# A change to a kernel

A Trainium2 kernel in raw Bass. Each change is traced through the code before it is run; then its result is given, and at the end why.

## The inputs

The reference program's inputs, by name, type and shape:

~~~text
dense_ctx: float32 [1024, 16]
ids: int32 [1024, 24]
tbl_0: float32 [1000, 16]
tbl_1: float32 [125000, 16]
tbl_2: float32 [125000, 16]
tbl_3: float32 [1250, 16]
tbl_4: float32 [1000, 16]
tbl_5: float32 [12500, 16]
tbl_6: float32 [1250, 16]
tbl_7: float32 [12500, 16]
tbl_8: float32 [1000, 16]
tbl_9: float32 [1250, 16]
tbl_10: float32 [1000, 16]
tbl_11: float32 [1250, 16]
tbl_12: float32 [12500, 16]
tbl_13: float32 [1250, 16]
tbl_14: float32 [1000, 16]
tbl_15: float32 [1250, 16]
tbl_16: float32 [1250, 16]
tbl_17: float32 [12500, 16]
tbl_18: float32 [1000, 16]
tbl_19: float32 [125000, 16]
tbl_20: float32 [125000, 16]
tbl_21: float32 [125000, 16]
tbl_22: float32 [1250, 16]
tbl_23: float32 [125000, 16]
W_top1: float32 [208, 512]
b_top1: float32 [512]
W_top2: float32 [512, 256]
b_top2: float32 [256]
W_top3: float32 [256, 1]
L0_rec_W0: float32 [576, 64]
L0_rec_W1: float32 [1536, 64]
L0_rec_W2: float32 [1536, 64]
~~~

## The kernel

This version passes the check below. Lines that stand in the diff are not repeated here, as marked.

~~~python
from contextlib import ExitStack
import numpy as np
import concourse.bass as bass
from concourse import mybir
F32 = mybir.dt.float32
BF16 = mybir.dt.bfloat16
I32 = mybir.dt.int32
ALU = mybir.AluOpType
ACT = mybir.ActivationFunctionType
AX_X = mybir.AxisListType.X
P = 128
B, F, D = 1024, 24, 16
H = 64
TILES = B // P
COLS = D * P
BLK = 512
HALF = 2 * BLK
PARTS = 3
FP = PARTS * F
N1 = 512
N2 = 256
JS = F // 2 + 1
J_CHUNK = P // F
# ... lines 24 to 69 stand in the diff
MLP_OUTS = [(layer, g, m) for layer, g in ((0, 0), (0, 1), (1, 0), (0, 2), (1, 1), (2, 0), (1, 2), (2, 1), (2, 2))
            for m in range(MLP_M[layer])]
GK = 4
GROUPS = P // 8
NC = L2_CHUNKS + 1
def build_tower(nc, ids, tables, w0a, w0b, w1, w2, wt1a, wt1b, bt1, wt2, bt2, wt3, dense_t, sel_in,
                mask_in, ident_in, out):
    with ExitStack() as ctx:
        def sb(name, shape, dt=F32):
            return ctx.enter_context(nc.sbuf_tensor(name, shape, dt))
        def sem(name):
            return ctx.enter_context(nc.semaphore(name))
        sel = sb("sel", [FP, SEL_COLS], BF16)
        mask = sb("mask", [P, 8])
        ident = sb("ident", [P, P])
        ident_b = sb("ident_b", [P, P], BF16)
        w0_a = sb("w0_a", [COMMON_ROWS, L1_CHUNKS, H])
        w0_b = sb("w0_b", [COMMON_ROWS, L1_CHUNKS, H])
        w0 = sb("w0", [COMMON_ROWS, L1_CHUNKS, H])
        w1_sb = sb("w1_sb", [P, L2_CHUNKS, H])
        w2_sb = sb("w2_sb", [P, L2_CHUNKS, H])
        wt1a_sb = sb("wt1a_sb", [P, N1])
        wt1b_sb = sb("wt1b_sb", [H + D, N1])
        wt2_sb = sb("wt2_sb", [P, N1 // P, N2])
        wt3_sb = sb("wt3_sb", [P, N2 // P])
        bt1_sb = sb("bt1_sb", [P, N1 // P])
        bt2_sb = sb("bt2_sb", [P, N2 // P])
        ids_sb = sb("ids_sb", [P, TILES, F], I32)
        emb = [sb(f"emb{s}", [P, F * D]) for s in range(2)]
        rest = sb("rest", [P, F * D])
# ... lines 100 to 107 stand in the diff
        x0diag = sb("x0diag", [P, GROUPS, 2, 8, NC])
        gram = sb("gram", [P, NC, P])
        z23 = sb("z23", [P, B])
        z1 = sb("z1", [P, 2 * TILES, BLK // D])
        zin_b = sb("zin_b", [H + D, B])
# ... lines 113 to 124 stand in the diff
        misc = ctx.enter_context(nc.psum_tensor("misc", [P, BLK], F32))
        xt_bank = [bank[0:FP, :].bitcast(BF16) for bank in (misc, acc1)]
        const_in = sem("const_in")
        mlp_in = sem("mlp_in")
        ids_in = sem("ids_in")
        const_done = sem("const_done")
        gathered = [sem(f"gathered{s}") for s in range(2)]
        split_step = sem("split_step")
        misc_ready = sem("misc_ready")
# ... lines 134 to 141 stand in the diff
        z1_done = sem("z1_done")
        x2_done = sem("x2_done")
        z1_copied = sem("z1_copied")
        mlp_ready = sem("mlp_ready")
        mlp_done = sem("mlp_done")
        stored = sem("stored")
        def item(i, n):
            return PRO + PER_STEP * i + n
        def plan(i):
            return MIDDLE if not isinstance(i, int) else FIRST if i == 0 else FINAL if i == TILES - 1 else MIDDLE
# ... lines 152 to 158 stand in the diff
            return list(plan(i).side.values()).index(("xt", 1))
        def has_next(i):
# ... lines 161 to 166 stand in the diff
            if not (isinstance(value, int) and value <= 0):
                eng.wait_ge(s, value)
        def cols(h, half):
            return slice((2 * h + half) * BLK, (2 * h + half + 1) * BLK)
        def group_cols(t, k):
            return t[:, k * P:(k + 1) * P]
        def steps(eng, body):
            body(0, 0)
            with eng.Fori(0, (TILES - 2) // 2) as turn:
# ... lines 176 to 188 stand in the diff
            eng.wait_ge(split_step, 4 * t + 2)
            eng.tensor_copy(parts[:, :, F:2 * F], r).then_inc(split_step, 1)
            eng.wait_ge(split_step, 4 * t + 3)
            eng.tensor_tensor(parts[:, :, 2 * F:3 * F], r, parts[:, :, F:2 * F], ALU.subtract)\
                .then_inc(split_step, 1)
        block = ctx.enter_context(nc.Block())
        @block.sync
        def _(sp):
            sp.dma_start(ids_sb[:, :, :], ids.rearrange("(t p) f -> p t f", p=P)).then_inc(ids_in, 16)
            for dst, src in ((sel, sel_in), (ident, ident_in), (mask, mask_in), (w0_a, w0a), (w0_b, w0b),
                             (w1_sb, w1), (w2_sb, w2)):
                sp.dma_start(dst[:], src).then_inc(const_in, 16)
# ... lines 201 to 221 stand in the diff
        @block.gpsimd
        def _(pool):
            def gather(t):
                e3 = emb[t % 2][:, :].rearrange("p (f d) -> p f d", f=F)
                if t >= 2:
                    pool.wait_ge(split_step, 4 * (t - 1))
                for f in range(F):
                    pool.indirect_dma_start(
                        out=e3[:, f, :], out_offset=None, in_=tables[f],
# ... lines 231 to 240 stand in the diff
            dve.tensor_tensor(w0[:, :, :], w0_a[:, :, :], w0_b[:, :, :], ALU.add).then_inc(const_done, 1)
            for k in range(GROUPS):
                last = dve.tensor_copy(x0diag[:, k, :, :, L2_CHUNKS],
# ... lines 244 to 252 stand in the diff
            def sum_x1(tile, h):
# ... lines 254 to 262 stand in the diff
                product(n, what, spread[n % 2], 0, n % PAIR_BUFS)
# ... lines 264 to 289 stand in the diff
            def copy(dst, src):
                return act.activation(dst, src, ACT.Copy)
            def take(number, what, slot, i):
                kind, r = what
                act.wait_ge(misc_ready, number + 1)
                if kind == "xt":
                    copy(x0parts[1 - slot][:, :].rearrange("p (k d r) -> p d k r", d=D, r=8)[:, r * 8:(r + 1) * 8],
                         xt_bank[r].rearrange("p (d k r) -> p d k r", d=8, r=8)).then_inc(misc_free, 1)
                elif kind == "x0t":
                    x0 = misc[:, 0:GROUPS * F].rearrange("p (k e c) -> p k e c", k=GROUPS, e=2)
                    for b in range(8):
                        last = act.activation(x0diag[:, :, :, b, 0:L2_CHUNKS], x0, ACT.Copy, scale=mask[:, b:b + 1])
                    last.then_inc(misc_free, 1)
                elif kind == "x2t":
                    copy(x2t[:, r * 8:(r + 1) * 8, :].rearrange("p (e k) h -> p k e h", e=2),
                         misc[:, :].rearrange("p (k e h) -> p k e h", k=4, e=2)).then_inc(misc_free, 1)
                elif kind == "z3":
                    at = (i - 1) * P
                    act.wait_ge(misc_free, number)
                    copy(z23[0:H, bass.ds(at, P)], gram[0:H, L2_CHUNKS, :])
                    for b in range(2):
                        last = copy(z23[H:P, bass.ds(at + b * (P // 2), P // 2)], misc[b * H:(b + 1) * H, 0:P // 2])
                    last.then_inc(misc_free, 1)
# ... lines 313 to 332 stand in the diff
            act.wait_ge(const_in, 16 * 7)
            copy(ident_b[:, :], ident[:, :]).then_inc(const_done, 1)
# ... lines 335 to 348 stand in the diff
                        take(rounds(i) + rnd, side[n], slot, i)
                        rnd += 1
                    if has_next(i):
# ... lines 352 to 369 stand in the diff
                    take(base + o, TAIL_ROUNDS[o], 0, TILES)
                at, n = MLP_COLS[g]
                act.wait_ge(mlp_ready, o + 1)
                if layer == 2:
                    for b in range(2):
                        last = copy(y[:, at + b * n // 2:at + (b + 1) * n // 2], bank(o)[b * H:b * H + 1, 0:n // 2])
                    last.then_inc(mlp_done, 1)
                else:
                    hidden, bias = ((h1, bt1_sb), (h2_rows, bt2_sb))[layer]
                    act.activation(hidden(m)[:, at:at + n], bank(o)[:, 0:n], ACT.Relu,
                                   bias=bias[:, m:m + 1]).then_inc(mlp_done, 1)
        @block.tensor
        def _(pe):
            def spread_x0(first, rows, src, h, ring):
                for half in range(2):
                    last = pe.matmul(spread[ring][0:rows, half * BLK:(half + 1) * BLK], sel[:, first:first + rows],
# ... lines 386 to 407 stand in the diff
                    pe.wait_ge(z1_done, 2 * i + 2)
                else:
                    after(pe, misc_free, number)
                if what[0] == "x2t":
                    pe.wait_ge(x2_done, 2 * i)
            def side_round(what, slot, i):
                kind, r = what
                if kind == "xt":
                    pe.wait_ge(split_step, 4 * (i + 1) + 4)
                    for d in range(8):
                        last = pe.transpose(xt_bank[r][:, d * P:(d + 1) * P], parts[:, r * 8 + d, :], ident_b[:, :])
                elif kind == "x0t":
                    for k in range(GROUPS):
                        last = pe.matmul(misc[:, k * F:(k + 1) * F], group_cols(x0parts[slot][:, :], k),
                                         sel[:, SEL_FIELDS:SEL_FIELDS + F], start=True, stop=True)
                elif kind == "x2t":
                    for k in range(4):
                        last = pe.transpose(misc[:, k * P:(k + 1) * P], group_cols(x2[:, r, :], k), ident[:, :])
                elif kind == "z3":
                    for c in range(L2_CHUNKS):
                        for b in range(2):
                            last = pe.matmul(misc[b * H:(b + 1) * H, 0:P // 2], w2_sb[:, c, :],
                                             gram[:, c, b * (P // 2):(b + 1) * (P // 2)],
                                             start=(c == 0), stop=(c == L2_CHUNKS - 1))
                else:
                    for k in range(GK):
                        for e in range(2):
                            last = pe.matmul(misc[e * H:(e + 1) * H, k * 8 * NC:(k + 1) * 8 * NC],
                                             x2t[:, r * GK + k, :], x0diag[:, r * GK + k, e, :, :],
                                             start=True, stop=True)
                last.then_inc(misc_ready, 1)
            pe.wait_ge(const_done, 3)
            side_round(("xt", 0), 1, -1)
            side_round(("xt", 1), 1, -1)
# ... lines 442 to 457 stand in the diff
                rnd = 0
                uses = plan(i).spreads
                for n, what in enumerate(items):
                    late = n in side and side[n][0] == "x2t"
                    if n in side:
                        if not has_last(i) and rnd == 0:
                            pe.wait_ge(z1_done, 2)
# ... lines 465 to 493 stand in the diff
            steps(pe, body)
            count = len(L2_ITEMS)
            for n in range(count - LAG, count):
                contract(item(TILES - 1, n), L2_ITEMS[n], TILES - 1, n % PAIR_BUFS)
            base = rounds(TILES - 1) + len(SIDE_LAST)
            pe.wait_ge(mlp_in, 16 * 7)
            pe.wait_ge(z1_copied, 2)
            for o, (layer, g, m) in enumerate(MLP_OUTS):
                if o < len(TAIL_ROUNDS):
                    side_waits(base + o, TAIL_ROUNDS[o], TILES)
                    side_round(TAIL_ROUNDS[o], 0, TILES)
                at, n = MLP_COLS[g]
                if layer == 0 and g == 2:
                    pe.wait_ge(misc_free, base + len(TAIL_ROUNDS))
                after(pe, mlp_done, o - 3)
                if layer > 0:
                    pe.wait_ge(mlp_done, MLP_OUTS.index((layer - 1, g, MLP_M[layer - 1] - 1)) + 1)
                if layer == 0:
                    pe.matmul(bank(o)[:, 0:n], wt1b_sb[:, m * P:(m + 1) * P], zin_b[:, at:at + n],
                              start=True, stop=False)
                    last = pe.matmul(bank(o)[:, 0:n], wt1a_sb[:, m * P:(m + 1) * P], z23[:, at:at + n],
                                     start=False, stop=True)
                elif layer == 1:
                    for k in range(N1 // P):
                        last = pe.matmul(bank(o)[:, 0:n], wt2_sb[:, k, m * P:(m + 1) * P], h1(k)[:, at:at + n],
                                         start=(k == 0), stop=(k == N1 // P - 1))
                else:
                    for k in range(N2 // P):
                        for b in range(2):
                            last = pe.matmul(bank(o)[b * H:b * H + 1, 0:n // 2], wt3_sb[:, k:k + 1],
                                             h2[:, k, at + b * n // 2:at + (b + 1) * n // 2],
                                             start=(k == 0), stop=(k == N2 // P - 1))
                last.then_inc(mlp_ready, 1)
def selectors():
    sel = np.zeros((PARTS, F, SEL_COLS), mybir.dt.np(BF16))
    for c in range(L1_CHUNKS):
        for m in range(L1_ROWS[c]):
# ... lines 531 to 536 stand in the diff
def layer1_rows(w):
    w = w.reshape(F, F, H)
    a = np.zeros((L1_CHUNKS, J_CHUNK, F, H), w.dtype)
    b = np.zeros((L1_CHUNKS, J_CHUNK, F, H), w.dtype)
    for j in range(JS):
        for f in range(F):
            g = (f + j) % F
            a[j // J_CHUNK, j % J_CHUNK, f] = w[f, g]
# ... lines 545 to 550 stand in the diff
    x = {k: np.asarray(v) for k, v in inputs.items()}
    w0a, w0b = layer1_rows(x["L0_rec_W0"])
    wt1 = x["W_top1"]
    group = np.arange(P)[:, None] % 8 == np.arange(8)[None, :]
    arrays = {
# ... lines 556 to 562 stand in the diff
        "bt1": x["b_top1"].reshape(N1 // P, P).T,
        "wt2": x["W_top2"].reshape(N1 // P, P, N2).transpose(1, 0, 2),
        "bt2": x["b_top2"].reshape(N2 // P, P).T,
        "wt3": x["W_top3"].reshape(N2 // P, P).T,
        "dense_t": x["dense_ctx"].T,
        "sel": selectors(),
        "mask": group.astype(np.float32),
        "ident": np.eye(P, dtype=np.float32),
    }
    for f in range(F):
        arrays[f"tbl_{f}"] = x[f"tbl_{f}"]
    arrays = {k: np.ascontiguousarray(v) for k, v in arrays.items()}
    nc = bacc.Bacc("TRN2", target_bir_lowering=False, num_devices=1)
    ap = {k: nc.dram_tensor(f"in_{k}", v.shape, mybir.dt.from_np(v.dtype), kind="ExternalInput").ap()
          for k, v in arrays.items()}
    out = nc.dram_tensor("out_y", (B, 1), F32, kind="ExternalOutput").ap()
    build_tower(nc, ap["ids"], [ap[f"tbl_{f}"] for f in range(F)], ap["w0a"], ap["w0b"], ap["w1"],
                ap["w2"], ap["wt1a"], ap["wt1b"], ap["bt1"], ap["wt2"], ap["bt2"], ap["wt3"], ap["dense_t"],
                ap["sel"], ap["mask"], ap["ident"], out)
    got = run_bass_kernel_spmd(nc, [{f"in_{k}": v for k, v in arrays.items()}], core_ids=[0])
    return got.results[0]["out_y"]
~~~

## The check

Each version is built for the chip and then run in the instruction-level simulator with its race detector on. The run must end, and the outputs must be finite and agree with the reference within bounds. A version can fail by a data race, a semaphore race, a deadlock, NaN or inf, wrong values, a read of memory that it has not written, or a refusal by the build. The simulator fills memory that was never written with NaN and refuses most reads of bytes that still belong to an earlier tile.

## Change 1, to the kernel above

~~~diff
--- before.py
+++ after.py
@@ -24,46 +24,56 @@
 L1_CHUNKS = -(-JS // J_CHUNK)
 L1_ROWS = [F * min(J_CHUNK, JS - J_CHUNK * c) for c in range(L1_CHUNKS)]
 COMMON_ROWS = J_CHUNK * F
-L2_CHUNKS = F // 2
+FIELD_GROUPS, FIELDS = 3, 8
+UNIT_GROUPS, UNITS = 4, 16
+L2_CHUNKS = FIELD_GROUPS * UNIT_GROUPS
 SEL_L1 = 0
 SEL_COMMON = SEL_L1 + L1_CHUNKS * COMMON_ROWS
-SEL_FIELDS = SEL_COMMON + COMMON_ROWS
+SEL_ROWS = SEL_COMMON + COMMON_ROWS
+SEL_FIELDS = SEL_ROWS + FIELD_GROUPS * P
 SEL_COLS = SEL_FIELDS + F
-L2_ITEMS = [("L2", c, h) for c in range(L2_CHUNKS) for h in range(2)]
-L1_ITEMS = [[("L1", c, h) for c in range(L1_CHUNKS)] for h in range(2)]
-L1_AT = [(10, 12, 13), (20, 22, 23)]
-def full_step():
-    places = {n: what for half, ns in zip(L1_ITEMS, L1_AT) for what, n in zip(half, ns)}
-    rest = iter(L2_ITEMS)
-    return [places[n] if n in places else next(rest) for n in range(len(L2_ITEMS) + len(places))]
-FULL = full_step()
-PER_STEP = len(FULL)
-FIRST_ITEMS = L1_ITEMS[0] + L1_ITEMS[1]
-PRO = len(FIRST_ITEMS)
+L2_ITEMS = [("L2", g, j, h) for h in range(2) for g in range(FIELD_GROUPS) for j in range(UNIT_GROUPS)]
+L1_ITEMS = [("L1", c, 0, h) for h in range(2) for c in range(L1_CHUNKS)]
+SETS = 2 * FIELD_GROUPS
 LAG = 3
 PAIR_BUFS = 6
-AHEAD = 1
-DMA_BUFS = 4
-assert L2_CHUNKS % DMA_BUFS == 0
-COMMON_AT = (6, 8)
-COMMON_AT_FIRST = (9, 10)
-SIDE = {3: ("xt", 0), 4: ("xt", 1), 6: ("x2t", 0), 9: ("x2t", 1), 11: ("gram", 0), 13: ("gram", 1),
-        15: ("gram", 2), 17: ("gram", 3), 19: ("x0t", 0), 23: ("z3", 0)}
-SIDE_FIRST = {6: ("xt", 0), 7: ("xt", 1), 23: ("x0t", 0)}
+PRO = len(L1_ITEMS)
+class Plan:
+    def __init__(self, l1_at=(), common_at=(), common_slot=(), side=(), split_at=None, place={}):
+        self.side, self.split_at, self.common_at = dict(side), split_at, common_at
+        rest = iter(L2_ITEMS)
+        places = dict(zip(l1_at, L1_ITEMS))
+        count = len(L2_ITEMS) + len(l1_at)
+        self.items = [places[n] if n in places else next(rest) for n in range(count)]
+        self.sets = [[n for n, w in enumerate(self.items) if w[0] == "L2" and (w[3], w[1]) == (k // 3, k % 3)]
+                     for k in range(SETS)]
+        self.l1_last = [max((n for n, w in enumerate(self.items) if w[0] == "L1" and w[3] == h), default=None)
+                        for h in range(2)]
+        uses = [(max(0, ns[0] - 1), k % 2, ("rows", k)) for k, ns in enumerate(self.sets)]
+        uses += [(at, slot, ("common", h)) for h, (at, slot) in enumerate(zip(common_at, common_slot))]
+        for n in l1_at:
+            live = sum(ns[0] <= n for ns in self.sets) - 1
+            uses.append((n - 1, (live + 1) % 2, ("item", n)))
+        self.spreads = sorted(uses, key=lambda use: use[0])
+        self.uses = [use for _, _, use in self.spreads]
+        self.slots = {use: slot for _, slot, use in self.spreads}
+        self.before = {}
+        last = {}
+        for use in self.uses:
+            self.before[use] = last.get(self.slots[use])
+            last[self.slots[use]] = use
+    def source(self, n):
+        return ("item", n) if self.items[n][0] == "L1" else ("rows", 3 * self.items[n][3] + self.items[n][1])
+SIDE = {3: ("xt", 0), 5: ("xt", 1), 7: ("x2t", 0), 9: ("x2t", 1), 11: ("gram", 0), 13: ("gram", 1),
+        15: ("gram", 2), 17: ("gram", 3), 19: ("x0t", 0), 24: ("z3", 0)}
+SIDE_FIRST = {7: ("xt", 0), 8: ("xt", 1), 23: ("x0t", 0)}
 SIDE_LAST = {n: s for n, s in SIDE.items() if s[0] != "xt"}
-class Plan:
-    def __init__(self, items, common_at, side):
-        self.items, self.common_at, self.side = items, common_at, side
-        uses = [(at, ("common", h)) for h, at in enumerate(common_at)]
-        uses += [(max(0, n - AHEAD), ("item", n)) for n, what in enumerate(items) if what[0] == "L1"]
-        self.spreads = sorted(uses)
-        self.uses = [use for _, use in self.spreads]
-        self.l1_last = [max((n for n, w in enumerate(items) if w[0] == "L1" and w[2] == h), default=None)
-                        for h in range(2)]
-MIDDLE = Plan(FULL, COMMON_AT, SIDE)
-FIRST = Plan(FULL, COMMON_AT_FIRST, SIDE_FIRST)
-FINAL = Plan(L2_ITEMS, (), SIDE_LAST)
-assert FIRST.uses[-2:] == MIDDLE.uses[-2:]
+MIDDLE = Plan((11, 14, 16, 21, 23, 27), (6, 9), (0, 1), SIDE, 0)
+FIRST = Plan((15, 18, 20, 24, 26, 27), (10, 13), (1, 0), SIDE_FIRST, 5)
+FINAL = Plan(side=SIDE_LAST)
+PER_STEP = len(MIDDLE.items)
+assert FIRST.items[-LAG:] == MIDDLE.items[-LAG:] and PER_STEP % PAIR_BUFS == 0 and PRO % PAIR_BUFS == 0
+SUM_AT = 4
 TAIL_ROUNDS = [("x2t", 0), ("x2t", 1)] + [("gram", r) for r in range(4)] + [("z3", 0)]
 MLP_COLS = [(0, BLK), (BLK, B - P - BLK), (B - P, P)]
 MLP_M = [N1 // P, N2 // P, 1]
@@ -100,8 +110,8 @@
         parts = sb("parts", [P, D, FP], BF16)
         x0parts = [sb(f"x0parts{s}", [FP, COLS], BF16) for s in range(2)]
         common = sb("common", [COMMON_ROWS, COLS])
-        x1 = [sb(f"x1_{s}", [P, COLS]) for s in range(2)]
-        spread_in = [sb(f"spread_in{s}", [P, COLS]) for s in range(DMA_BUFS)]
+        x1 = sb("x1", [P, 2, BLK])
+        units = [sb(f"units{s}", [P, UNIT_GROUPS, COLS]) for s in range(2)]
         pairs = [sb(f"pairs{s}", [P, HALF]) for s in range(PAIR_BUFS)]
         x2 = sb("x2", [P, 2, BLK])
         x2t = sb("x2t", [P, GROUPS, H])
@@ -113,12 +123,12 @@
         h2 = sb("h2", [P, N2 // P, B])
         y = sb("y", [1, B])
         def h1(m):
-            return x1[m // 2][:, (m % 2) * B:(m % 2 + 1) * B]
+            return units[0][:, m, 0:B]
         def h2_rows(m):
             return h2[:, m, :]
         def bank(n):
             return spread[n // 2 % 2][:, n % 2 * BLK:(n % 2 + 1) * BLK]
-        x0_dram = [nc.dram_tensor(f"x0_dram{s}", (F, COLS), F32).ap() for s in range(2)]
+        x1_dram = [nc.dram_tensor(f"x1_dram{h}", (H, HALF), F32).ap() for h in range(2)]
         spread = [ctx.enter_context(nc.psum_tensor(f"spread{s}", [P, HALF], F32)) for s in range(2)]
         acc2 = ctx.enter_context(nc.psum_tensor("acc2", [P, 2, BLK], F32))
         acc1 = ctx.enter_context(nc.psum_tensor("acc1", [P, BLK], F32))
@@ -134,8 +144,8 @@
         misc_free = sem("misc_free")
         spread_ready = sem("spread_ready")
         common_done = sem("common_done")
-        x0_stored = [sem(f"x0_stored{s}") for s in range(2)]
-        spread_landed = [sem(f"spread_landed{s}") for s in range(DMA_BUFS)]
+        x1_stored = sem("x1_stored")
+        units_in = [[[sem(f"units_in{s}_{h}_{j}") for j in range(UNIT_GROUPS)] for h in range(2)] for s in range(2)]
         pairs_done = sem("pairs_done")
         main_done = sem("main_done")
         x1_done = sem("x1_done")
@@ -152,7 +162,7 @@
         def spread_number(i, use):
             return (2 + PRO) + len(MIDDLE.uses) * i + plan(i).uses.index(use)
         def spread_slot(i, use):
-            return plan(i).uses.index(use) % 2
+            return plan(i).slots[use]
         def rounds(i):
             return 2 if isinstance(i, int) and i == 0 else 2 + len(SIDE_FIRST) + len(SIDE) * (i - 1)
         def last_transpose(i):
@@ -161,6 +171,8 @@
             return not (isinstance(i, int) and i == TILES - 1)
         def has_last(i):
             return not (isinstance(i, int) and i == 0)
+        def has_earlier(t):
+            return not (isinstance(t, int) and t < 2)
         def x1_bank(tile, h):
             return misc if isinstance(tile, int) and tile == 0 and h == 1 else acc1
         def after(eng, s, value):
@@ -176,13 +188,11 @@
                 body(turn * 2 + 1, 1)
                 body(turn * 2 + 2, 0)
             body(TILES - 1, 1)
-        def split(eng, t):
-            src = emb[t % 2][:, :].rearrange("p (f d) -> p d f", f=F)
+        def split(eng, t, par):
+            src = emb[par][:, :].rearrange("p (f d) -> p d f", f=F)
             r = rest[:, :].rearrange("p (d f) -> p d f", f=F)
-            eng.wait_ge(gathered[t % 2], (t // 2 + 1) * 16 * F)
-            if t > 0:
-                before = 2 if t == 1 else rounds(t - 2) + last_transpose(t - 2) + 1
-                eng.wait_ge(misc_ready, before)
+            eng.wait_ge(gathered[par], (t - par) * (8 * F) + 16 * F)
+            after(eng, common_done, 2 * t)
             eng.tensor_copy(parts[:, :, 0:F], src).then_inc(split_step, 1)
             eng.wait_ge(split_step, 4 * t + 1)
             eng.tensor_tensor(r, src, parts[:, :, 0:F], ALU.subtract).then_inc(split_step, 1)
@@ -201,21 +211,28 @@
             for dst, src in ((wt1a_sb[:, :], wt1a), (wt1b_sb[:, :], wt1b), (wt2_sb[:, :, :], wt2), (wt3_sb[:, :], wt3),
                              (bt1_sb[:, :], bt1), (bt2_sb[:, :], bt2), (zin_b[H:H + D, :], dense_t)):
                 sp.dma_start(dst, src).then_inc(mlp_in, 16)
-            def body(i, slot):
-                items = plan(i).items
-                for c in range(L2_CHUNKS):
-                    if c >= DMA_BUFS:
-                        sp.wait_ge(pairs_done, item(i, items.index(("L2", c - DMA_BUFS, 1))) + 1)
-                    elif has_last(i):
-                        last_use = FULL.index(("L2", L2_CHUNKS + c - DMA_BUFS, 1)) - PER_STEP
-                        sp.wait_ge(pairs_done, item(i, last_use) + 1)
-                    if c == 0:
-                        sp.wait_ge(x0_stored[slot], (i - slot) * 8 + 16)
-                    for e in range(2):
-                        sp.dma_start(spread_in[c % DMA_BUFS][e * H:(e + 1) * H, :],
-                                     x0_dram[slot][2 * c + e:2 * c + e + 1, :].to_broadcast([H, COLS]))\
-                            .then_inc(spread_landed[c % DMA_BUFS], 16)
-            steps(sp, body)
+            def spread_units(t, slot, h):
+                sp.wait_ge(x1_done, 2 * t + h + 1)
+                for half in range(2):
+                    sp.dma_start(x1_dram[h][:, half * BLK:(half + 1) * BLK], x1[half * H:(half + 1) * H, h, :])\
+                        .then_inc(x1_stored, 16)
+                sp.wait_ge(x1_stored, 64 * t + 32 * (h + 1))
+                for j in range(UNIT_GROUPS):
+                    if has_earlier(t):
+                        last = MIDDLE.items.index(("L2", FIELD_GROUPS - 1, j, h))
+                        sp.wait_ge(pairs_done, item(t - 2, last) + 1)
+                    rows = x1_dram[h][j * UNITS:(j + 1) * UNITS, :].rearrange("v (u c) -> v u c", u=1)
+                    sp.dma_start(units[slot][:, j, h * HALF:(h + 1) * HALF], rows.to_broadcast([UNITS, FIELDS, HALF]))\
+                        .then_inc(units_in[slot][h][j], 16)
+            for h in range(2):
+                spread_units(0, 0, h)
+            for h in range(2):
+                spread_units(1, 1, h)
+            with sp.Fori(0, (TILES - 2) // 2) as turn:
+                for h in range(2):
+                    spread_units(turn * 2 + 2, 0, h)
+                for h in range(2):
+                    spread_units(turn * 2 + 3, 1, h)
             sp.wait_ge(mlp_done, len(MLP_OUTS))
             sp.dma_start(out.rearrange("b o -> o b"), y[:, :]).then_inc(stored, 16)
             sp.wait_ge(stored, 16)
@@ -231,10 +248,8 @@
                         in_offset=bass.IndirectOffsetOnAxis(ap=ids_sb[:, t, f:f + 1], axis=0),
                     ).then_inc(gathered[t % 2], 16)
             pool.wait_ge(ids_in, 16)
-            gather(0)
-            for t in range(1, TILES):
+            for t in range(TILES):
                 gather(t)
-                split(pool, t)
         @block.vector
         def _(dve):
             dve.wait_ge(const_in, 16 * 7)
@@ -244,9 +259,9 @@
                                        mask[:, :].rearrange("p (a b) -> p a b", a=1).to_broadcast([P, 2, 8]))
             last.then_inc(const_done, 1)
             def product(number, what, source, slot, buf):
-                layer, c, h = what
+                layer, c, j, h = what
                 rows = P if layer == "L2" else L1_ROWS[c]
-                other = x1[slot] if layer == "L2" else common
+                other = units[slot][:, j, :] if layer == "L2" else common
                 after(dve, main_done, number - PAIR_BUFS + 1)
                 dve.tensor_tensor(pairs[buf][0:rows, :], source[0:rows, :],
                                   other[0:rows, h * HALF:(h + 1) * HALF], ALU.mult).then_inc(pairs_done, 1)
@@ -254,9 +269,9 @@
                 dve.tensor_reduce(z1[:, bass.ds(tile * 2 + h, 1), :].rearrange("p a (k r) -> p (a k) r", r=8),
                                   x1_bank(tile, h)[:, :].rearrange("p (k d r) -> p k r d", d=D, r=8),
                                   AX_X, ALU.add).then_inc(z1_done, 1)
-            split(dve, 0)
-            for n, what in enumerate(FIRST_ITEMS):
-                dve.wait_ge(common_done, what[2] + 1)
+            split(dve, 0, 0)
+            for n, what in enumerate(L1_ITEMS):
+                dve.wait_ge(common_done, what[3] + 1)
                 if n == 5:
                     dve.wait_ge(x1_done, 1)
                 dve.wait_ge(spread_ready, 2 + n + 1)
@@ -264,26 +279,25 @@
                 if n == 5:
                     sum_x1(0, 0)
             def body(i, slot):
-                z1_at = plan(i).l1_last[0] + LAG + 3 if has_next(i) else None
+                z1_at = plan(i).l1_last[0] + LAG + 2 if has_next(i) else None
                 for n, what in enumerate(plan(i).items):
-                    layer, c, h = what
-                    if c == 0 and layer == "L2":
-                        dve.wait_ge(x1_done, 2 * i + h + 1)
-                    if c == 0 and layer == "L1":
-                        dve.wait_ge(common_done, 2 * (i + 1) + h + 1)
+                    layer, c, j, h = what
+                    if n == plan(i).split_at:
+                        split(dve, i + 1, 1 - slot)
+                    if n == SUM_AT:
+                        dve.wait_ge(x1_done, 2 * i + 2)
+                        sum_x1(i, 1)
                     if n == z1_at:
                         dve.wait_ge(x1_done, 2 * (i + 1) + 1)
-                    if layer == "L2":
-                        source = spread_in[c % DMA_BUFS][:, h * HALF:(h + 1) * HALF]
-                        dve.wait_ge(spread_landed[c % DMA_BUFS], 32 * (L2_CHUNKS // DMA_BUFS * i + c // DMA_BUFS + 1))
-                    else:
-                        source = spread[spread_slot(i, ("item", n))]
-                        dve.wait_ge(spread_ready, spread_number(i, ("item", n)) + 1)
-                    product(item(i, n), what, source, slot, n % PAIR_BUFS)
-                    if what == ("L2", 0, 1):
-                        sum_x1(i, 1)
-                    if n == z1_at:
                         sum_x1(i + 1, 0)
+                    if layer == "L1" and c == 0:
+                        dve.wait_ge(common_done, 2 * (i + 1) + h + 1)
+                    if layer == "L2" and c == 0:
+                        dve.wait_ge(units_in[slot][h][j], (i - slot) * 8 + 16)
+                    use = plan(i).source(n)
+                    if layer == "L1" or j == 0:
+                        dve.wait_ge(spread_ready, spread_number(i, use) + 1)
+                    product(item(i, n), what, spread[spread_slot(i, use)], slot, n % PAIR_BUFS)
             steps(dve, body)
         @block.scalar
         def _(act):
@@ -313,20 +327,13 @@
                 else:
                     copy(gram[:, :, r * GK * 8:(r + 1) * GK * 8],
                          misc[:, 0:GK * 8 * NC].rearrange("p (b c) -> p c b", c=NC)).then_inc(misc_free, 1)
-            def take_common(number, buf, h, tile, slot):
-                if h == 0:
-                    after(act, x0_stored[1 - slot], (tile - 1 + slot) * 8)
+            def take_common(number, buf, h):
                 act.wait_ge(spread_ready, number + 1)
                 copy(common[:, h * HALF:(h + 1) * HALF], spread[buf][0:COMMON_ROWS, :]).then_inc(common_done, 1)
-                if h == 1:
-                    act.wait_ge(common_done, 2 * tile + 2)
-                    act.dma_start(x0_dram[slot], common[0:F, :]).then_inc(x0_stored[slot], 16)
-            def take_x1(last_item, h, slot, bank):
+            def take_x1(last_item, tile, h, bank):
+                after(act, x1_stored, 64 * (tile - 1) + 32 * (h + 1))
                 act.wait_ge(main_done, last_item + 1)
-                for half in range(2):
-                    for dup in range(2):
-                        last = copy(x1[slot][dup * H:(dup + 1) * H, cols(h, half)], bank[half * H:(half + 1) * H, :])
-                last.then_inc(x1_done, 1)
+                copy(x1[:, h, :], bank[:, :]).then_inc(x1_done, 1)
             def take_x2(last_item, h):
                 act.wait_ge(main_done, last_item + 1)
                 copy(x2[:, h, :], acc2[:, h, :]).then_inc(x2_done, 1)
@@ -335,14 +342,14 @@
             take(0, ("xt", 0), 1, 0)
             take(1, ("xt", 1), 1, 0)
             for h in range(2):
-                take_common(h, h, h, 0, 0)
+                take_common(h, h, h)
             for h in range(2):
-                take_x1(3 * h + 2, h, 0, x1_bank(0, h))
+                take_x1(3 * h + 2, 0, h, x1_bank(0, h))
             def body(i, slot):
                 side = plan(i).side
                 if has_last(i):
-                    take_x2(item(i, -2), 0)
                     take_x2(item(i, -1), 1)
+                x2_at = plan(i).sets[FIELD_GROUPS - 1][-1]
                 rnd = 0
                 for n in range(len(plan(i).items) + LAG):
                     if n in side:
@@ -352,18 +359,19 @@
                         for h in range(2):
                             if n == plan(i).common_at[h]:
                                 use = ("common", h)
-                                take_common(spread_number(i, use), spread_slot(i, use), h, i + 1, 1 - slot)
+                                take_common(spread_number(i, use), spread_slot(i, use), h)
                         for h in range(2):
                             if n == plan(i).l1_last[h] + LAG:
-                                take_x1(item(i, plan(i).l1_last[h]), h, 1 - slot, acc1)
+                                take_x1(item(i, plan(i).l1_last[h]), i + 1, h, acc1)
+                    if n == x2_at + LAG:
+                        take_x2(item(i, x2_at), 0)
             steps(act, body)
             act.wait_ge(z1_done, 2 * TILES)
             for half in range(2):
                 copy(zin_b[0:H, :].rearrange("p (t e b) -> p e t b", e=2, b=BLK // D)[:, half],
                      z1[half * H:(half + 1) * H, :, :]).then_inc(z1_copied, 1)
             act.wait_ge(mlp_in, 16 * 7)
-            for h in range(2):
-                take_x2(item(TILES - 1, len(L2_ITEMS) - 2 + h), h)
+            take_x2(item(TILES - 1, len(L2_ITEMS) - 1), 1)
             base = rounds(TILES - 1) + len(SIDE_LAST)
             for o, (layer, g, m) in enumerate(MLP_OUTS):
                 if o < len(TAIL_ROUNDS):
@@ -386,22 +394,23 @@
                                      src[:, cols(h, half)], start=True, stop=True)
                 last.then_inc(spread_ready, 1)
             def spread_item(what, x0_next, ring):
-                _, c, h = what
+                _, c, _, h = what
                 spread_x0(SEL_L1 + c * COMMON_ROWS, L1_ROWS[c], x0_next, h, ring)
             def contract(number, what, tile, buf):
-                layer, c, h = what
-                if c == 0 and layer == "L2":
+                layer, c, j, h = what
+                first, final = (c, j) == (0, 0), (c, j) == ((FIELD_GROUPS - 1, UNIT_GROUPS - 1) if layer == "L2"
+                                                            else (L1_CHUNKS - 1, 0))
+                if first and layer == "L2":
                     after(pe, x2_done, 2 * (tile - 1) + h + 1)
-                if c == 0 and layer == "L1" and not (isinstance(tile, int) and tile == 0):
+                if first and layer == "L1" and not (isinstance(tile, int) and tile == 0):
                     pe.wait_ge(z1_done, 2 * tile + h)
                 pe.wait_ge(pairs_done, number + 1)
-                chunks = L2_CHUNKS if layer == "L2" else L1_CHUNKS
                 for half in range(2):
                     rows = P if layer == "L2" else L1_ROWS[c]
-                    w = w1_sb[:, c, :] if layer == "L2" else w0[0:rows, c, :]
+                    w = w1_sb[:, c * UNIT_GROUPS + j, :] if layer == "L2" else w0[0:rows, c, :]
                     acc = acc2[:, h, :] if layer == "L2" else x1_bank(tile, h)
                     last = pe.matmul(acc[half * H:(half + 1) * H, :], w, pairs[buf][0:rows, half * BLK:(half + 1) * BLK],
-                                     start=(c == 0), stop=(c == chunks - 1))
+                                     start=first, stop=final)
                 last.then_inc(main_done, 1)
             def side_waits(number, what, i):
                 if what == ("xt", 1):
@@ -442,16 +451,16 @@
             pe.wait_ge(misc_free, 2)
             for h in range(2):
                 spread_x0(SEL_COMMON, COMMON_ROWS, x0parts[0], h, h)
-            for n, what in enumerate(FIRST_ITEMS):
+            for n, what in enumerate(L1_ITEMS):
                 if n < 2:
                     pe.wait_ge(common_done, n + 1)
                 else:
                     pe.wait_ge(pairs_done, n - 1)
                 spread_item(what, x0parts[0], n % 2)
                 if n >= LAG:
-                    contract(n - LAG, FIRST_ITEMS[n - LAG], 0, (n - LAG) % PAIR_BUFS)
+                    contract(n - LAG, L1_ITEMS[n - LAG], 0, (n - LAG) % PAIR_BUFS)
             for n in range(PRO - LAG, PRO):
-                contract(n, FIRST_ITEMS[n], 0, n % PAIR_BUFS)
+                contract(n, L1_ITEMS[n], 0, n % PAIR_BUFS)
             def body(i, slot):
                 side = plan(i).side
                 items = plan(i).items
@@ -465,29 +474,31 @@
                         side_waits(rounds(i) + rnd, side[n], i)
                         if not late:
                             side_round(side[n], slot, i)
-                    for q, (place, use) in enumerate(uses):
+                    for place, buf, use in uses:
                         if place != n:
                             continue
-                        if q < 2 and not has_last(i):
-                            pe.wait_ge(pairs_done, item(i, q - 2) + 1)
-                        elif q < 2:
-                            pe.wait_ge(pairs_done, item(i, MIDDLE.uses[q - 2][1] - PER_STEP) + 1)
-                        elif uses[q - 2][1][0] == "item":
-                            pe.wait_ge(pairs_done, item(i, uses[q - 2][1][1]) + 1)
+                        earlier = plan(i).before[use]
+                        if earlier is None:
+                            pe.wait_ge(pairs_done, item(i, buf - 2) + 1)
+                        elif earlier[0] == "item":
+                            pe.wait_ge(pairs_done, item(i, earlier[1]) + 1)
+                        elif earlier[0] == "rows":
+                            pe.wait_ge(pairs_done, item(i, plan(i).sets[earlier[1]][-1]) + 1)
                         else:
-                            pe.wait_ge(common_done, 2 + 2 * i + uses[q - 2][1][1] + 1)
-                        buf = spread_slot(i, use)
+                            pe.wait_ge(common_done, 2 + 2 * i + earlier[1] + 1)
                         if use[0] == "common":
                             if use[1] == 0:
                                 pe.wait_ge(misc_free, rounds(i) + last_transpose(i) + 1)
                             spread_x0(SEL_COMMON, COMMON_ROWS, x0parts[1 - slot], use[1], buf)
+                        elif use[0] == "rows":
+                            spread_x0(SEL_ROWS + use[1] % FIELD_GROUPS * P, P, x0parts[slot], use[1] // FIELD_GROUPS, buf)
                         else:
                             spread_item(items[use[1]], x0parts[1 - slot], buf)
                     if n >= LAG:
                         old = items[n - LAG]
                         contract(item(i, n - LAG), old, i if old[0] == "L2" else i + 1, (n - LAG) % PAIR_BUFS)
                     elif has_last(i):
-                        contract(item(i, n - LAG), FULL[n - LAG], i - 1, (n - LAG) % PAIR_BUFS)
+                        contract(item(i, n - LAG), MIDDLE.items[n - LAG], i if MIDDLE.items[n - LAG][0] == "L1" else i - 1, (n - LAG) % PAIR_BUFS)
                     if late:
                         side_round(side[n], slot, i)
                     rnd += n in side
@@ -531,6 +542,9 @@
             sel[:, (m % F + J_CHUNK * c + m // F) % F, SEL_L1 + c * COMMON_ROWS + m] = 1
     for m in range(COMMON_ROWS):
         sel[:, m % F, SEL_COMMON + m] = 1
+    for g in range(FIELD_GROUPS):
+        for m in range(P):
+            sel[:, g * FIELDS + m % FIELDS, SEL_ROWS + g * P + m] = 1
     for m in range(F):
         sel[:, 2 * (m % L2_CHUNKS) + m // L2_CHUNKS, SEL_FIELDS + m] = 1
     return sel.reshape(FP, SEL_COLS)
@@ -545,6 +559,9 @@
             if 0 < j < F // 2:
                 b[j // J_CHUNK, j % J_CHUNK, f] = w[g, f]
     return [np.ascontiguousarray(x.reshape(L1_CHUNKS, COMMON_ROWS, H).transpose(1, 0, 2)) for x in (a, b)]
+def layer2_rows(w):
+    w = w.reshape(FIELD_GROUPS, FIELDS, UNIT_GROUPS, UNITS, H)
+    return w.transpose(3, 1, 0, 2, 4).reshape(P, L2_CHUNKS, H)
 def kernel(**inputs):
     import concourse.bacc as bacc
     from concourse.bass_utils import run_bass_kernel_spmd
@@ -556,7 +573,7 @@
         "ids": x["ids"],
         "w0a": w0a,
         "w0b": w0b,
-        "w1": x["L0_rec_W1"].reshape(L2_CHUNKS, P, H).transpose(1, 0, 2),
+        "w1": layer2_rows(x["L0_rec_W1"]),
         "w2": x["L0_rec_W2"].reshape(L2_CHUNKS, P, H).transpose(1, 0, 2),
         "wt1a": wt1[H:3 * H],
         "wt1b": np.concatenate([wt1[0:H], wt1[3 * H:]]),
~~~

### Trace

1. The hunks, in the diff's order.
   - Constants and `Plan`: L2 items become (layer, g, j, h). Spreads get explicit slots, and `SIDE`, `SIDE_FIRST` and the L1 places move. `FINAL = Plan(side=SIDE_LAST)`.
   - Buffers: `x1` shrinks to [P, 2, 512], `spread_in` goes, and two `units` of [P, 4, 2048] arrive.
   - `h1` moves to `units[0]`, and `x0_dram` becomes `x1_dram`.
   - Semaphores: `x1_stored` and 16 `units_in` replace `x0_stored` and `spread_landed`.
   - `spread_slot` and `has_earlier` change. `split` takes `par` and waits on `common_done`.
   - SP: `spread_units` stores x1 and broadcasts it back.
   - Pool only gathers.
   - DVE: takes over every split, moves the `sum_x1` calls, and reads x0 from PSUM `spread` for L2.
   - ACT: shorter `take_common` and `take_x1`; `take_x2` for h=0 moves into the body's item loop.
   - PE: first/final flags, "rows" spreads, and waits through `before`.
   - Host: `SEL_ROWS` columns and `layer2_rows`.

2. Item tables by hand. MIDDLE has 24 L2 items plus L1 at 11, 14, 16, 21, 23, 27, so 30 items. Its sets are 0-3; 4-7; 8, 9, 10, 12; 13, 15, 17, 18; 19, 20, 22, 24; 25, 26, 28, 29. FIRST has L1 at 15, 18, 20, 24, 26, 27 and also 30 items. Its sets are 0-3; 4-7; 8-11; 12, 13, 14, 16; 17, 19, 21, 22; 23, 25, 28, 29. FINAL has `count = len(L2_ITEMS) + len(l1_at)` = 24 + 0, so n runs 0 to 23. Items 27 to 29 agree in FIRST and MIDDLE, 30 % 6 = 0 and 6 % 6 = 0, so the assert holds.

3. Can a spread overwrite a live slot? MIDDLE slot 0 gets rows0@0, common0@6, rows2@7, item14@13, item16@15, rows4@18, item27@26. Slot 1 gets rows1@3, common1@9, item11@10, rows3@12, item21@20, item23@22, rows5@24. Each waits for its predecessor's last reader; for example item14 at place 13 waits on product 12. Across steps, `item(i, buf - 2)` gives items 28 and 29, after item 27 (slot 0) and with rows5's last (slot 1). FIRST behaves alike, and both have 14 uses, so `spread_number` counts correctly. The slots are safe.

4. Is `parts` safe with split on DVE? Split t waits `common_done` 2t, which needs both commons of tile t-1, hence their transposes. `gathered[par]` for t=2 asks (2-0)*192+384 = 768, two rounds of 24*16. Pool waits `4 * (t - 1)` before it refills `emb`. The r and parts steps carry `split_step` waits. Nothing is loose here.

5. x1 path. SP waits `x1_done` 2t+h+1, issues two stores, and waits `x1_stored` 64t+32(h+1), so no later store is in flight to fill that count. ACT's overwrite of `x1[:, h, :]` for tile t waits 64(t-1)+32(h+1), exactly the stores of tile t-1. Can the tile t+1 store overtake the broadcast reads of `x1_dram[h]`? For h=1, products 13, 15, 17, 18 wait on `units_in`, and x1 of tile t+1 depends on product 27, later on DVE. For h=0, products 0 to 3 precede 16. The chain closes both.

6. `units` reuse: tile 2 waits on MIDDLE indices 8, 9, 10, 12 and 25, 26, 28, 29 of step 0, while FIRST uses 8 to 11 and 23, 25, 28, 29. Each is no later than the wait. DVE's value (i-slot)*8+16 is 16 for tile 0 and 32 for tile 2, as incremented.

7. Layout: partition m pairs field g*8 + m%8 with unit j*16 + m//8. `layer2_rows` transposes to (unit, field, g, j), giving the same order. The broadcast source is [16, 8, 1024] against a [128, 1024] destination. The element order matches; whether the builder takes the unequal shapes is not visible in the printed lines. PSUM feeds one DVE input, SBUF the other, which is legal.

8. Space: the printed tensors come to about 184 KiB per partition (units 64, pairs 24, x0diag 13, the rest smaller), below the roughly 208 KiB the Trainium skill (SBUF) states as usable.

9. acc1, acc2 and x2. `x2_done` goes 1 in step 0, then 2 and 3 in step 1. Contract of tile 1 asks 1 and 2. The (x2t) round of step i asks 2i, met by ACT's h=1 take at body start. In MIDDLE, z1 for h=0 is summed at DVE n=21, after PE n=19 contracted item 16, and PE needs it at n=24. No cycle appears. `xt 1` at n=5 asks `z1_done` 2i+2, supplied at DVE n=4.

10. Side rounds per step, PE against ACT. PE runs `for n, what in enumerate(items)` with `items = plan(i).items`. ACT runs `for n in range(len(plan(i).items) + LAG)` and takes whenever `n in side`. In MIDDLE the last key, 24, is below 30 on both. In FIRST the last key is 23, also below 30. FINAL: does every key of SIDE_LAST lie below 24? `SIDE` now holds `24: ("z3", 0)` where it held 23, and `SIDE_LAST` keeps it. PE stops at n=23, so it never issues that z3 round. ACT's range is 27, so it reaches n=24 and calls `take` for it.

11. Following it with numbers. rounds(7) = 2 + 3 + 10*6 = 65. SIDE_LAST has 8 entries, of which PE issues 7, leaving `misc_ready` at 72. ACT's take of z3 has number 65+7 = 72 and executes `act.wait_ge(misc_ready, number + 1)`, that is 73. PE leaves the body, contracts items 21 to 23, then meets `pe.wait_ge(z1_copied, 2)`. `z1_copied` is incremented only by ACT after `steps(act, body)`, behind the stuck take. Even past it, `side_waits(73, ...)` would want `misc_free` 73. Could another instruction raise `misc_ready`? Only `last.then_inc(misc_ready, 1)` in `side_round` is printed, and the next call is in the tail, after the `z1_copied` wait. The diff shows the body's end, `rnd += n in side`, followed by the tail, so no catch-up round stands there.

12. Remaining effects: DVE can finish its products, while SP waits for ever on `mlp_done`. `h1` in `units[0]` would be harmless, since tile 7 uses `units[1]`.

13. Weighing: the one certain fault is in the final step, where ACT waits for a 73rd `misc_ready` that PE would give only after ACT's own `z1_copied`. It needs no particular schedule. No race or wrong operand was found that would come earlier; a refusal of the broadcast shape is possible but unsupported. The forecast is a deadlock between ACT and PE at the end of tile 7.

Verdict before the run: it deadlocks (chance of passing: 3 in 100).

### Result

The version deadlocked.

~~~text
DeadlockException: Deadlock detected!
simulate(): machine quiescent with 5 timeline(s) still parked — deadlock:
  Core 0: ACT waits for PE, PE waits for ACT.
  The program has branches, so an instruction said to be still to come may never run.
  Core 0: ACT is stuck at I-1760 (EventSemaphore, just before kernel.py:305): misc_ready (Sem107) is 72 and must be >= 73. PE I-2942 (Matmult, kernel.py:434) would add 1, but comes 4 instructions after I-2938, where PE is stuck; 6 more instructions would add to it.
  Core 0: PE is stuck at I-2938 (EventSemaphore, just before kernel.py:434): z1_copied (Sem133) is 0 and must be >= 2. ACT I-1765 (Activation, kernel.py:305) would add 1, but comes 4 instructions after I-1760, where ACT is stuck; 1 more instruction would add to it.
  Core 0: DVE is stuck at I-3110 (EventSemaphore, just after kernel.py:266): barrier_Pool_Activation_PE_DVE_SP_release (Sem97) is 0 and must be >= 1. PL I-3115 (EventSemaphore) would add 4, but comes 1 instruction after I-3114, where PL is stuck.
  Core 0: PL is stuck at I-3114 (EventSemaphore, just after kernel.py:246): barrier_Pool_Activation_PE_DVE_SP_gather (Sem96) is 1 and must be >= 4. ACT I-3105 (Drain, just after kernel.py:305) would add 1, but comes 43 instructions after I-1760, where ACT is stuck; 2 more instructions would add to it.
  Core 0: SP is stuck at I-223 (DMACopy, kernel.py:237): mlp_done (Sem135) is 0 and must be >= 21. ACT I-1773 (Activation, kernel.py:387) would add 1, but comes 9 instructions after I-1760, where ACT is stuck; 20 more instructions would add to it.
~~~

## Trying a fix

Steps 10 and 11 found it: `SIDE_LAST` keeps z3 at 24, past FINAL's last item 23, so `misc_ready` stays at 72 under ACT's 73 and `z1_copied` at 0 under PE's 2. Clamping the key in `SIDE_LAST` supplies the round to both engines and leaves MIDDLE unchanged.

~~~diff
--- before.py
+++ after.py
@@ -68,5 +68,5 @@
         15: ("gram", 2), 17: ("gram", 3), 19: ("x0t", 0), 24: ("z3", 0)}
 SIDE_FIRST = {7: ("xt", 0), 8: ("xt", 1), 23: ("x0t", 0)}
-SIDE_LAST = {n: s for n, s in SIDE.items() if s[0] != "xt"}
+SIDE_LAST = {min(n, len(L2_ITEMS) - 1): s for n, s in SIDE.items() if s[0] != "xt"}
 MIDDLE = Plan((11, 14, 16, 21, 23, 27), (6, 9), (0, 1), SIDE, 0)
 FIRST = Plan((15, 18, 20, 24, 26, 27), (10, 13), (1, 0), SIDE_FIRST, 5)
~~~

FINAL now has z3 at 23, after x0t at 19; no other key moves or collides. PE issues eight rounds, `misc_ready` reaches 73, and ACT goes on to `z1_copied`. The tail base of 73 then matches. The tail, with `h1` in `units[0]`, has not run yet and could hide a race or wrong values, but its waits on `main_done` and `misc_free` appear to cover it. A pass is likely. Chance of passing: 90 in 100.

The patched version passed the check.

The pass confirms that the last z3 round was the missing one and that the tail, which the failing run never reached, agrees with its count. The patch cures the fault: it adds no wait and moves one round of the final step one item earlier, with no part of the change given up. Key 23 in `SIDE` itself would also bring the round inside the final plan, but it would move the round in MIDDLE too. The patched version was not run on a chip.

## Why change 1 failed

The deciding rule comes from the code: PE must issue each round that ACT takes before PE waits for anything that ACT gives only after that take. Here that means that the key must lie inside PE's range, although ACT's range is longer by `LAG`. Before the change the same two ranges met a final plan of 24 items too, and key 23 for z3 kept the round inside both. The semaphore cycle is in the program itself, so a chip would hang too (not run).

The trace in hindsight. The forecast of a deadlock was right, and for the reported cause. Steps 10 and 11 decided it, and both hold.

The runs settle step 7's doubt: the build accepted the [16, 8, 1024] broadcast source, and the passing outputs bear out the layout. The failing run also bears out step 12, as SP is parked on `mlp_done` and DVE has reached the closing barrier. Step 11 relied on the end of PE's body, and the message confirms that no catch-up round stands there.

To carry over. When a side-work table is keyed by item index and shared by plans of different length, check each key against the shortest plan on every engine that walks it, above all where one engine's range is longer by a lag.
